# Moving the W1 low-half and b1 folding off the first chunks: low half computed on VectorE from PSUM, b1 matmuls after phase 1, key-side norms one step earlier

A Trainium2 kernel in raw Bass, reviewed for correctness before it was run.

## The reference

~~~python
import numpy as np
import jax
import jax.numpy as jnp
def _softmax(x, axis=-1):
    return jax.nn.softmax(x, axis=axis)
def _gelu(x):
    return jax.nn.gelu(x, approximate=True)
def _silu(x):
    return jax.nn.silu(x)
def _sigmoid(x):
    return jax.nn.sigmoid(x)
def _layernorm(x, axis=-1, eps=1e-05):
    m = jnp.mean(x, axis=axis, keepdims=True)
    v = jnp.var(x, axis=axis, keepdims=True)
    return (x - m) / jnp.sqrt(v + eps)
def _scatter_add(tgt, idx, src, axis=0):
    return tgt.at[idx].add(src)
def _segment_sum(src, seg, n):
    return jax.ops.segment_sum(src, seg, n)
kernel_name = 'mk_xattn_ffn_d1_seqx_r8_70d7e3'
def setup_inputs(seed: int=0):
    np.random.seed(seed)
    _w = jnp.asarray
    def _rec_inputs():
        import jax
        import jax.numpy as jnp
        _rk = jax.random.key(seed)
        x = -0.0003929 + 0.9999 * jax.random.normal(jax.random.fold_in(_rk, 1), (128, 64, 128), jnp.float32)
        _lenS = 64 - jax.random.randint(jax.random.fold_in(_rk, 7), (128,), 0, max(1, 64 // 4) + 1, jnp.int32)
        _lenS2 = 64 - jax.random.randint(jax.random.fold_in(_rk, 8), (128,), 0, max(1, 64 // 4) + 1, jnp.int32)
        _ctx_1024P = jax.random.normal(jax.random.fold_in(_rk, 11), (128, 16, 128), jnp.float32)
        _ctx_1024c = jax.random.dirichlet(jax.random.fold_in(_rk, 511), 0.3 * jnp.ones((16,), jnp.float32), (128, 64))
        _ctx_1024t = jnp.einsum('bsk,bkd->bsd', _ctx_1024c, _ctx_1024P)
        _ctx_1024t = _ctx_1024t * jax.lax.rsqrt(jnp.mean(jnp.square(_ctx_1024t)) + 1e-12) * 0.953939
        ctx_1024 = 2.81802e-05 + 1.00001 * (_ctx_1024t + 0.3 * jax.random.normal(jax.random.fold_in(_rk, 611), (128, 64, 128), jnp.float32))
        return (x, ctx_1024)
    x, ctx_1024 = _rec_inputs()
    def _L0_xattn_setup():
        import jax, jax.numpy as jnp
        import numpy as np
        EPS = 1e-08
        LN_EPS = 1e-05
        def _layernorm(x, g, b):
            mu = jnp.mean(x, axis=-1, keepdims=True)
            var = jnp.var(x, axis=-1, keepdims=True)
            return (x - mu) * jax.lax.rsqrt(var + LN_EPS) * g + b
        def _prob(x):
            x = jnp.tanh(x) * 0.499 + 0.5
            return jnp.clip(x / (jnp.sum(x, axis=-1, keepdims=True) + EPS), EPS)
        key = jax.random.key(seed)
        ks = jax.random.split(key, 8)
        B, N, D = (8, 256, 128)
        H = 4 * D
        s = 0.02
        return {'q': jax.random.normal(ks[0], (B, N, D), jnp.float32), 'k': jax.random.normal(ks[1], (B, N, D), jnp.float32), 'v': jax.random.normal(ks[2], (B, N, D), jnp.float32), 'W_diff': jax.random.normal(ks[3], (D, D), jnp.float32) * s, 'b_diff': jnp.zeros((D,), jnp.float32), 'ln_g': jnp.ones((D,), jnp.float32), 'ln_b': jnp.zeros((D,), jnp.float32), 'W1': jax.random.normal(ks[4], (H, D), jnp.float32) * s, 'b1': jnp.zeros((H,), jnp.float32), 'W2': jax.random.normal(ks[5], (D, H), jnp.float32) * s, 'b2': jnp.zeros((D,), jnp.float32)}
    _L0_xattn_all = _L0_xattn_setup()
    _L0_xattn_in = {k: v for k, v in _L0_xattn_all.items() if k in ('W_diff', 'b_diff', 'ln_g', 'ln_b', 'W1', 'b1', 'W2', 'b2')}
    del _L0_xattn_all
    def _L0_ffn_setup():
        import jax, jax.numpy as jnp
        import numpy as np
        FP8_MAX = 448.0
        SCALE = 1.0
        _FP8_DTYPE = getattr(jnp, 'float8_e4m3fn', jnp.float16)
        def quantize_e4m3(t, scale):
            return jnp.clip(t / scale, -FP8_MAX, FP8_MAX).astype(_FP8_DTYPE)
        key = jax.random.key(seed)
        kx, kw = jax.random.split(key)
        B, N, C, F = (8, 512, 128, 128)
        x = jax.random.normal(kx, (B, N, C), dtype=jnp.float32)
        weight = jax.random.normal(kw, (F, C), dtype=jnp.float32) * 0.02
        bias = jnp.zeros((F,), dtype=jnp.float32)
        return {'x': x, 'weight': weight, 'bias': bias}
    _L0_ffn_all = _L0_ffn_setup()
    _L0_ffn_in = {k: v for k, v in _L0_ffn_all.items() if k in ('weight', 'bias')}
    del _L0_ffn_all
    return {'x': x, 'ctx_1024': ctx_1024, 'L0_xattn_W_diff': _L0_xattn_in['W_diff'], 'L0_xattn_b_diff': _L0_xattn_in['b_diff'], 'L0_xattn_ln_g': _L0_xattn_in['ln_g'], 'L0_xattn_ln_b': _L0_xattn_in['ln_b'], 'L0_xattn_W1': _L0_xattn_in['W1'], 'L0_xattn_b1': _L0_xattn_in['b1'], 'L0_xattn_W2': _L0_xattn_in['W2'], 'L0_xattn_b2': _L0_xattn_in['b2'], 'L0_ffn_weight': _L0_ffn_in['weight'], 'L0_ffn_bias': _L0_ffn_in['bias']}
def reference(x, ctx_1024, L0_xattn_W_diff, L0_xattn_b_diff, L0_xattn_ln_g, L0_xattn_ln_b, L0_xattn_W1, L0_xattn_b1, L0_xattn_W2, L0_xattn_b2, L0_ffn_weight, L0_ffn_bias):
    import jax
    import jax.numpy as jnp
    def _L0_xattn_ref(q, k, v, W_diff, b_diff, ln_g, ln_b, W1, b1, W2, b2):
        import jax, jax.numpy as jnp
        import numpy as np
        EPS = 1e-08
        LN_EPS = 1e-05
        def _layernorm(x, g, b):
            mu = jnp.mean(x, axis=-1, keepdims=True)
            var = jnp.var(x, axis=-1, keepdims=True)
            return (x - mu) * jax.lax.rsqrt(var + LN_EPS) * g + b
        def _prob(x):
            x = jnp.tanh(x) * 0.499 + 0.5
            return jnp.clip(x / (jnp.sum(x, axis=-1, keepdims=True) + EPS), EPS)
        D = q.shape[-1]
        q_prob = _prob(q)
        k_prob = _prob(k)
        log_ratio = jnp.log(q_prob) - jnp.log(k_prob)
        sid = jnp.einsum('bnd,bmd->bnm', q_prob - k_prob, log_ratio)
        sid_sim = -sid
        attn = jax.nn.softmax(sid_sim / D ** 0.5, axis=-1)
        attn_feat = jnp.einsum('bnm,bmd->bnd', attn, v)
        f_diff = (v - attn_feat) @ W_diff.T + b_diff + q
        h = _layernorm(f_diff, ln_g, ln_b)
        mlp = jax.nn.gelu(h @ W1.T + b1, approximate=False) @ W2.T + b2
        out = mlp + f_diff
        return _layernorm(out, ln_g, ln_b)
    def _L0_ffn_ref(x, weight, bias):
        import jax, jax.numpy as jnp
        import numpy as np
        FP8_MAX = 448.0
        SCALE = 1.0
        _FP8_DTYPE = getattr(jnp, 'float8_e4m3fn', jnp.float16)
        def quantize_e4m3(t, scale):
            return jnp.clip(t / scale, -FP8_MAX, FP8_MAX).astype(_FP8_DTYPE)
        B, N, C = x.shape
        x2d = x.reshape(B * N, C)
        x_mat = quantize_e4m3(x2d, SCALE).astype(jnp.float16)
        w_mat = quantize_e4m3(weight, SCALE).astype(jnp.float16)
        out2d = (x_mat @ w_mat.T).astype(jnp.float32) * (SCALE * SCALE)
        out2d = out2d + bias
        return out2d.reshape(B, N, -1)
    x = x + _L0_xattn_ref(_layernorm(x, axis=-1), ctx_1024, ctx_1024, L0_xattn_W_diff, L0_xattn_b_diff, L0_xattn_ln_g, L0_xattn_ln_b, L0_xattn_W1, L0_xattn_b1, L0_xattn_W2, L0_xattn_b2)
    x = x + _L0_ffn_ref(_layernorm(x, axis=-1), L0_ffn_weight, L0_ffn_bias)
    return x
_drawn_inputs = setup_inputs
def setup_inputs(seed=0):
    import zlib
    import numpy as np
    out = dict(_drawn_inputs(seed))
    spreads = {'L0_xattn_b_diff': (0.0, 0.1),
     'L0_xattn_ln_g': (1.0, 0.2),
     'L0_xattn_ln_b': (0.0, 0.1),
     'L0_xattn_b1': (0.0, 0.735),
     'L0_xattn_b2': (0.0, 0.1),
     'L0_ffn_bias': (0.0, 0.1)}
    factors = {}
    for name, (base, spread) in spreads.items():
        noise = np.random.default_rng([zlib.crc32(name.encode()), seed]).standard_normal(out[name].shape)
        drawn = base * np.exp(spread * noise) if base else spread * noise
        out[name] = jnp.asarray(drawn.astype(out[name].dtype))
    for name, factor in factors.items():
        out[name] = (out[name] * factor).astype(out[name].dtype)
    return out
~~~

## The kernel before

This version passed the check below.

Parts that the change does not touch are left out, as marked.

~~~python
from contextlib import ExitStack
import concourse.bass as bass
from concourse import mybir
F32 = mybir.dt.float32
F32R = mybir.dt.float32r
BF16 = mybir.dt.bfloat16
F16 = mybir.dt.float16
F8 = mybir.dt.float8e4
ALU = mybir.AluOpType
ACT = mybir.ActivationFunctionType
AX = mybir.AxisListType
P = 128
LN_EPS = 1e-5
PROB_EPS = 1e-8
TANH_GAIN, TANH_SHIFT = 0.499, 0.5
E4M3FN_MAX = 448.0
E4M3_SAFE = 128.0
class Chunk:
    def __init__(self, half, odd, lag, chunks):
        self.n = 2 * half + (odd - lag)
        self.pair = half + (odd - lag) // 2
        self.buf = (odd - lag) % 2
        self.live = not isinstance(half, int) or 0 <= self.n < chunks
def wait(eng, sem, count):
    if isinstance(count, int) and count <= 0:
        return
    eng.wait_ge(sem, count)
def is_chunk(k, n):
    return isinstance(k.n, int) and k.n == n
def run_steps(eng, chunks, last_lag, step):
# ... lines 31 to 38 left out
def xattn_ffn_kernel(nc, x, ctx_in, W_diff, b_diff, ln_g, ln_b, W1, b1, W2, b2, Wf, bf, out):
    B, S, D = x.shape
    HID = W1.shape[0]
    HB = HID // P
    assert D == P and 2 * S == P
    T = B * S // P
    G = 4
    C = G * D
    NC = T // G
    EPW = 256
# ... lines 49 to 51 left out
    with ExitStack() as ctx:
        def sb(name, shape, dt=F32):
            return ctx.enter_context(nc.sbuf_tensor(name, shape, dt))
        def sem(name):
            return ctx.enter_context(nc.semaphore(name))
        bank = [ctx.enter_context(nc.psum_tensor(f"bank{i}", [P, 512], F32)) for i in range(8)]
        X = sb("X", [P, T * D])
        TQK = sb("TQK", [P, 2 * T * D])
        TQ = TQK[:, 0:T * D]
        TK = TQK[:, T * D:2 * T * D]
        F = sb("F", [P, T * D])
        PV = sb("PV", [P, T * (D + 1)])
        SUM = sb("SUM", [P, 2 * T])
        SUMQ, SUMK = SUM[:, 0:T], SUM[:, T:2 * T]
        NORM = sb("NORM", [P, 2 * T])
        RNORM = sb("RNORM", [P, 2 * T])
        GAINQ = sb("GAINQ", [P, T])
        GAINK = sb("GAINK", [P, T])
        HALFK = sb("HALFK", [P, T])
        SHIFT = sb("SHIFT", [P, T])
        NRATIO = sb("NRATIO", [P, T])
        LRATIO = sb("LRATIO", [P, T])
        VARF = sb("VARF", [P, T])
        RSTDF = sb("RSTDF", [P, T])
# ... lines 76 to 79 left out
        WdT = sb("WdT", [P, D])
        W1h = sb("W1h", [P, HID], F32R)
        W1l = sb("W1l", [P, HID], F32R)
        b1c = sb("b1c", [P, HB])
        b1_raw = sb("b1_raw", [P, HB])
        W2T = sb("W2T", [P, HB * D])
        Wf_raw = sb("Wf_raw", [P, D])
        Wf8 = sb("Wf8", [P, D], F8)
# ... lines 88 to 91 left out
        row_mean = sb("row_mean", [P, 1])
        g_col = sb("g_col", [P, 1])
        b_col = sb("b_col", [P, 1])
        LN_c = sb("LN_c", [P, 4 * C])
        ctx_c = LN_c[:, 0:2 * C]
        q_c = sb("q_c", [P, 2 * C])
        vT_c = sb("vT_c", [P, 2 * C])
        diff_c, dT_c = q_c, vT_c
        lT_c = sb("lT_c", [P, 2 * C])
        E_c = sb("E_c", [P, 2 * C])
        hTh = sb("hTh", [P, 2 * C], F32R)
        hTl = sb("hTl", [P, 2 * C], F32R)
        xstat = sb("xstat", [P, 2 * G * 6])
        xmv = sb("xmv", [P, 2 * G * 2])
        xgap = sb("xgap", [P, 2 * G])
        xvar = sb("xvar", [P, 2 * G])
        xrstd = sb("xrstd", [P, 2 * G])
        nrden = sb("nrden", [P, 2 * G])
        sso = sb("sso", [P, 2 * G])
        ovar = sb("ovar", [P, 2 * G])
        orstd = sb("orstd", [P, 2 * G])
        hid_c = TQ[:, 0:2 * HB * C]
        h_c = q_c
        x1_c = vT_c
        xq_c = ctx_c[:, 0:C // 2].bitcast(F8)
        xqT_c = ctx_c[:, C:2 * C].bitcast(BF16)
        r16_c = LN_c[:, 2 * C:3 * C].bitcast(F16)
        Wd_raw = E_c[:, 0:D]
        W1_raw, W1u = LN_c[:, 2 * C:2 * C + HB * D], LN_c[:, 3 * C:3 * C + HID]
        W2_raw, W1g = lT_c[:, 0:HID], lT_c[:, C:C + HID]
        wq = [SUM[:, :], NORM[:, :], RNORM[:, :]]
        centre = E_c[:, D:2 * D]
        VT_B, P_B = (bank[0], bank[7]), (bank[1], bank[2])
        D_B, L_B, S_B, EP_B = bank[2], bank[3], (bank[4], bank[7]), ((bank[5], bank[6]), (bank[0], bank[1]))
        M1_B, M2_B, HT_B, XQ_B, FF_B = (bank[0], bank[1]), (bank[2], bank[3]), bank[4], bank[5], bank[6]
        def chunk(t, k, width=C):
            return t[:, bass.ds(k.n * width, width)] if not isinstance(k.n, int) else t[:, k.n * width:(k.n + 1) * width]
        def buf(t, k, width=C):
            return t[:, k.buf * width:(k.buf + 1) * width]
        def tile(t, k, i):
            return t[:, k.buf * C + i * D:k.buf * C + (i + 1) * D]
        def tanh_both(k):
            sides = TQK[:, :].rearrange("p (s c) -> p s c", s=2)
            at = k.n * C
            return sides[:, :, bass.ds(at, C)] if not isinstance(at, int) else sides[:, :, at:at + C]
        def ln_tile(side, k, i):
            at = (2 * k.buf + side) * C + i * D
            return LN_c[:, at:at + D]
# ... lines 140 to 156 left out
        wd_in, bd_in, bd_ready, rows_in, w_in, wf_in, consts = sem("wd_in"), sem("bd_in"), sem("bd_ready"), sem("rows_in"), sem("w_in"), sem("wf_in"), sem("consts")
        rows_ready, wd_ps, wd_sb, w_ps, w_sb = (
            sem("rows_ready"), sem("wd_ps"), sem("wd_sb"), sem("w_ps"), sem("w_sb"))
        b1_ps, w_done, wf_step, wf_q, wf_ps, wf_sb, fb_ready, e_zero = (
            sem("b1_ps"), sem("w_done"), sem("wf_step"), sem("wf_q"), sem("wf_ps"), sem("wf_sb"),
            sem("fb_ready"), sem("e_zero"))
        x_in = [sem(f"x_in{i}") for i in range(2)]
        ctx_sem = [sem(f"ctx_in{i}") for i in range(2)]
        x_bn, x_halves, x_terms = sem("x_bn"), sem("x_halves"), sem("x_terms")
        x_var, x_rstd, xb_ready = sem("x_var"), sem("x_rstd"), sem("xb_ready")
        q_ready, qb_ready, pq_ready = sem("q_ready"), sem("qb_ready"), sem("pq_ready")
        tanh_k, tanh_q = sem("tanh_k"), sem("tanh_q")
        vT_ps, vT_sb, P_ps, P_sb = sem("vT_ps"), sem("vT_sb"), sem("P_ps"), sem("P_sb")
# ... lines 170 to 189 left out
        CONSTS = 8
        K_NORM_STEPS = 3
        EARLY = NC - 2
        block = ctx.enter_context(nc.Block())
        @block.sync
        def _(sp):
# ... lines 196 to 203 left out
            sp.dma_start(W1_raw.rearrange("p (j d) -> p j d", d=D),
                         W1.rearrange("(j p) d -> p j d", p=P)).then_inc(w_in, 16)
            sp.dma_start(W2_raw, W2).then_inc(w_in, 16)
            sp.dma_start(g_col[:, :], ln_g.unsqueeze(1), allow_slow_non_contiguous=True).then_inc(w_in, 16)
            sp.dma_start(b_col[:, :], ln_b.unsqueeze(1), allow_slow_non_contiguous=True).then_inc(w_in, 16)
            sp.dma_start(b1_raw[:, :], b1.rearrange("(j p) -> p j", p=P),
                         allow_slow_non_contiguous=True).then_inc(w_in, 16)
            for n in range(2, 4):
                load(Chunk(n // 2, n % 2, 0, NC))
# ... lines 213 to 226 left out
        def _(pool):
# ... lines 228 to 232 left out
            pool.wait_ge(consts, 3)
            pool.tensor_scalar(centre, ident[:, :], -1.0 / D, None, ALU.add).then_inc(consts, 1)
            pool.memset(eps_c[:, :], LN_EPS).then_inc(consts, 1)
            pool.tensor_copy(ident8[:, :], ident[:, :], saturate=False).then_inc(consts, 1)
            pool.memset(half_c[:, :], TANH_SHIFT).then_inc(consts, 1)
            pool.memset(PV[:, :].rearrange("p (t w) -> p t w", w=D + 1)[:, :, D:D + 1], -1.0).then_inc(consts, 1)
            def phase1(at):
                k = at(0)
                if k.live:
                    pool.wait_ge(x_var, k.n + 1)
                    wait(pool, q_ready, k.n - 1)
                    pool.tensor_tensor(buf(xrstd, k, G), buf(xvar, k, G), pow_c[:, :], ALU.pow).then_inc(x_rstd, 1)
                k = at(1)
                if k.live:
                    pool.wait_ge(q_ready, k.n + 1)
                    pool.tensor_tensor(tiles(chunk(F, k)), tiles(buf(q_c, k)), over_tiles(bd_r),
                                       ALU.add).then_inc(qb_ready, 1)
                if is_chunk(k, 2):
                    pool.wait_ge(w_ps, 1)
                    pool.memset(E_c[:, :], 0.0).then_inc(e_zero, 1)
                    pool.wait_ge(w_sb, 1)
                    pool.tensor_tensor(W1l[:, :], W1g, W1h[:, :].bitcast(F32), ALU.subtract).then_inc(w_done, 1)
            pool.wait_ge(bd_ready, 1)
            run_steps(pool, NC, 1, phase1)
            def phase2(at):
                k = at(0)
                if k.live:
                    wait(pool, dT_ps, k.n - 1)
                    if is_chunk(k, 1):
                        pool.wait_ge(tanh_q, NC)
                    pool.tensor_tensor(tiles(buf(diff_c, k)), tiles(chunk(TK, k)),
                                       over_features(per_tile(GAINK, k)), ALU.mult).then_inc(kscaled, 1)
                    pool.wait_ge(kscaled, k.n + 1)
                    if is_chunk(k, 0):
                        pool.wait_ge(shift_ready, 1)
                    pool.tensor_tensor(tiles(buf(diff_c, k)), tiles(buf(diff_c, k)),
                                       over_features(per_tile(SHIFT, k)), ALU.add).then_inc(kpart, 1)
                    pool.tensor_tensor(tiles(chunk(X, k)), tiles(chunk(X, k)), over_tiles(b_r),
                                       ALU.add).then_inc(xb_ready, 1)
            pool.wait_ge(k_norms, K_NORM_STEPS)
            pool.wait_ge(tanh_q, NC - 1)
            run_steps(pool, NC, 0, phase2)
            n = [0]
            def link(ins):
                n[0] += 1
                ins.then_inc(wf_step, 1)
                pool.wait_ge(wf_step, n[0])
            pool.wait_ge(wf_in, 16)
            link(pool.tensor_scalar(wq[0], Wf_raw[:, :], E4M3FN_MAX, -E4M3FN_MAX, ALU.min, ALU.max))
            link(pool.tensor_scalar(wq[1], wq[0], E4M3_SAFE, -E4M3_SAFE, ALU.min, ALU.max))
            link(pool.tensor_copy(Wf8[:, :], wq[1], saturate=False))
            link(pool.tensor_copy(wq[1], Wf8[:, :]))
            link(pool.tensor_scalar(wq[2], wq[0], 0.5, None, ALU.mult))
            link(pool.tensor_copy(Wf8[:, :], wq[2], saturate=False))
            link(pool.tensor_copy(wq[2], Wf8[:, :]))
            link(pool.tensor_scalar(wq[2], wq[2], 2.0, None, ALU.mult))
            link(pool.tensor_tensor(wq[0], wq[0], wq[0], ALU.mult))
            link(pool.tensor_scalar(wq[0], wq[0], E4M3_SAFE * E4M3_SAFE, None, ALU.is_gt))
            link(pool.tensor_tensor(wq[2], wq[2], wq[1], ALU.subtract))
            link(pool.tensor_tensor(wq[2], wq[2], wq[0], ALU.mult))
            pool.tensor_tensor(wq[1], wq[1], wq[2], ALU.add).then_inc(wf_q, 1)
            def phase3(at):
                k = at(2)
                if k.live:
                    pool.wait_ge(ovar_ready, k.n + 1)
                    wait(pool, xn_ready, k.n - 1)
                    pool.tensor_tensor(buf(ovar, k, G), buf(sso, k, G), eps_c[:, :], ALU.add).then_inc(oeps_ready, 1)
                    pool.wait_ge(oeps_ready, k.n + 1)
                    pool.tensor_tensor(buf(orstd, k, G), buf(ovar, k, G), pow_c[:, :], ALU.pow).then_inc(orstd_ready, 1)
                k = at(6)
                if k.live:
                    pool.wait_ge(r16_ready, k.n + 1)
                    pool.wait_ge(x1b_ready, k.n + 1)
                    pool.tensor_tensor(chunk(F, k), buf(r16_c, k), chunk(F, k), ALU.add).then_inc(y_ready, 1)
                k = at(4)
                if k.live:
                    pool.wait_ge(x1_ready, k.n + 1)
                    pool.tensor_tensor(tiles(chunk(F, k)), tiles(buf(x1_c, k)), over_tiles(bf_r),
                                       ALU.add).then_inc(x1b_ready, 1)
                k = at(0)
                if k.live:
                    pool.wait_ge(h_ready, k.n + 1)
                    pool.tensor_tensor(tiles(chunk(F, k)), tiles(chunk(F, k)), over_tiles(b2_r),
                                       ALU.add).then_inc(fb_ready, 1)
                k = at(3)
                if k.live:
# ... lines 319 to 324 left out
        def _(act):
            act.dma_start(Wd_raw, W_diff).then_inc(wd_in, 16)
            act.dma_start(bd_r, b_diff.unsqueeze(0).broadcast_to([P, D])).then_inc(bd_in, 16)
            act.wait_ge(wd_ps, 1)
            act.activation(WdT[:, :], bank[6][:, 0:D], ACT.Copy).then_inc(wd_sb, 1)
            def phase1(at):
                k = at(0)
# ... lines 332 to 339 left out
                    act.activation(buf(vT_c, k), VT_B[k.buf][:, :], ACT.Copy).then_inc(vT_sb, 1)
                k = at(1)
                if k.live:
                    act.wait_ge(P_ps, k.n + 1)
                    if is_chunk(k, 0):
                        act.wait_ge(consts, CONSTS)
                    act.activation(pv_chunk(k), tiles(P_B[k.buf][:, :]), ACT.Copy).then_inc(P_sb, 1)
                k = at(2)
                if k.live:
                    act.wait_ge(q_ready, k.n + 1)
                    for i in range(G):
                        last = act.activation(all_tile(TQ, k, i), tile(q_c, k, i), ACT.Tanh,
                                              accum_out=per_tile(SUMQ, k, i, 1))
                    last.then_inc(tanh_q, 1)
                if is_chunk(k, 0):
                    act.wait_ge(w_ps, 1)
                    act.wait_ge(w_in, 16 * 5)
                    act.activation(W1u, bank[3][:, :], ACT.Copy)
                    act.activation(W1g, bank[3][:, :], ACT.Identity, scale=g_col[:, 0:1])
                    act.activation(W1h[:, :], bank[3][:, :], ACT.Identity, scale=g_col[:, 0:1])
                    act.activation(W2T[:, :], bank[4][:, :], ACT.Copy).then_inc(w_sb, 1)
            run_steps(act, NC, 2, phase1)
            act.preload_act_table_set("natural_log_exp_and_others")
            def f_rstd(start, end):
                cols = slice(start * G, end * G)
                act.wait_ge(fvar_ready, end)
                act.activation(VARF[:, cols], VARF[:, cols], ACT.Ln, bias=eps_c[:, 0:1]).then_inc(fln_ready, 1)
                act.wait_ge(fln_ready, 1 if start == 0 else 2)
                act.activation(RSTDF[:, cols], VARF[:, cols], ACT.Exp, scale=-0.5).then_inc(frstd, 1)
            def phase2(at):
                k = at(0)
                if k.live:
                    wait(act, lr_ready, k.n - 1)
                    wait(act, lT_ps, k.n - 1)
                    act.activation(LN_c[:, k.buf * 2 * C:(k.buf + 1) * 2 * C].rearrange("p (s c) -> p s c", s=2),
                                   tanh_both(k), ACT.Ln, bias=half_c[:, 0:1], scale=TANH_GAIN).then_inc(ln_ready, 1)
                if is_chunk(k, 0):
                    act.wait_ge(nratio_ready, 1)
                    act.activation(LRATIO[:, :], NRATIO[:, :], ACT.Ln).then_inc(lratio, 1)
                k = at(2)
                if k.live:
                    act.wait_ge(s_ps, k.n + 1)
                    wait(act, ep_ps, k.n - 1)
                    for h in range(2):
                        rows_h = slice(h * S, (h + 1) * S)
                        last = act.activation(tiles(buf(E_c, k))[rows_h, :, rows_h],
                                              tiles(S_B[k.buf][:, :])[rows_h, :, rows_h],
                                              ACT.Exp, scale=-float(D) ** -0.5)
                    last.then_inc(e_ready, 1)
                k = at(1)
                if k.live:
# ... lines 391 to 393 left out
                    act.wait_ge(lT_ps, k.n + 1)
                    act.activation(buf(lT_c, k), L_B[:, :], ACT.Copy).then_inc(lT_sb, 1)
                k = at(3)
                if k.live:
                    act.wait_ge(f_ready, k.n + 1)
                    for i in range(G):
                        last = act.activation(all_tile(TK, k, i), all_tile(F, k, i), ACT.Square,
                                              scale=float(D) ** -0.5, accum_out=per_tile(VARF, k, i, 1))
                    last.then_inc(fvar_ready, 1)
                if is_chunk(k, EARLY - 1):
                    f_rstd(0, EARLY)
            act.wait_ge(w_done, 1)
            act.wait_ge(b1_ready, 1)
            act.wait_ge(e_zero, 1)
            run_steps(act, NC, 3, phase2)
            f_rstd(EARLY, NC)
            act.preload_act_table_set("gelu_and_others")
            act.wait_ge(wf_ps, 1)
            act.activation(WfT[:, :], bank[7][:, 0:D], ACT.Copy).then_inc(wf_sb, 1)
            def phase3(at):
                h, m, o, q = at(0), at(1), at(2), at(5)
                def gelu(j):
                    if m.live:
                        act.wait_ge(m1_ps, HB * m.n + (j + 1))
                        if j == 0:
                            wait(act, m2_ps, m.n - 1)
                        act.activation(buf(hid_c, m, HB * C)[:, j * C:(j + 1) * C], M1_B[j % 2][:, :], ACT.Gelu,
                                       bias=b1c[:, j:j + 1]).then_inc(gelu_ready, 1)
                gelu(0)
                gelu(1)
                if h.live:
                    act.wait_ge(hT_ps, h.n + 1)
                    wait(act, m1_ps, HB * (h.n - 1))
                    act.activation(buf(hTh, h), HT_B[:, :], ACT.Copy).then_inc(hi_ready, 1)
                if o.live:
                    act.wait_ge(o_ready, o.n + 1)
                    wait(act, oeps_ready, o.n - 1)
                    for i in range(G):
                        last = act.activation(all_tile(TK, o, i), all_tile(F, o, i), ACT.Square,
                                              scale=float(D) ** -0.5,
                                              accum_out=sso[:, o.buf * G + i:o.buf * G + i + 1])
                    last.then_inc(ovar_ready, 1)
# ... lines 436 to 446 left out
        def _(dve):
            def centre_row(row, steps_before):
                n = steps_before
                dve.tensor_reduce(row_mean[:, :], row, AX.X, ALU.add).then_inc(row_step, 1)
                dve.wait_ge(row_step, n + 1)
                dve.tensor_scalar(row_mean[:, :], row_mean[:, :], 1.0 / D, None, ALU.mult).then_inc(row_step, 1)
                dve.wait_ge(row_step, n + 2)
                return dve.tensor_scalar(row, row, row_mean[:, :], None, ALU.subtract)
            dve.wait_ge(bd_in, 16)
            centre_row(bd_r, 0).then_inc(bd_ready, 1)
            def stats_terms(k, taken, halves):
# ... lines 458 to 460 left out
                dve.wait_ge(taken, k.n + 1)
                dve.tensor_tensor(mv, st[:, :, 1:3], st[:, :, 4:6], ALU.add)
                dve.tensor_tensor(gap, st[:, :, 1], st[:, :, 4], ALU.subtract).then_inc(halves, 1)
            def stats_halves(k, halves, terms):
                mv = xmv[:, k.buf * G * 2:(k.buf + 1) * G * 2].rearrange("p (t s) -> p t s", s=2)
                gap = buf(xgap, k, G)
                dve.wait_ge(halves, k.n + 1)
                dve.scalar_tensor_tensor(out=gap, in0=gap, scalar=0.25, in1=gap, op0=ALU.mult, op1=ALU.mult)
                dve.tensor_scalar(mv[:, :, 1], mv[:, :, 1], 1.0 / D, LN_EPS, ALU.mult, ALU.add)
                dve.tensor_scalar(mv[:, :, 0], mv[:, :, 0], 0.5, None, ALU.mult).then_inc(terms, 1)
            def stats_var(k, terms, done):
                mv = xmv[:, k.buf * G * 2:(k.buf + 1) * G * 2].rearrange("p (t s) -> p t s", s=2)
                dve.wait_ge(terms, k.n + 1)
                dve.tensor_tensor(buf(xvar, k, G), buf(xgap, k, G), mv[:, :, 1], ALU.add).then_inc(done, 1)
            def k_side_norms():
                dve.wait_ge(tanh_k, NC)
                dve.tensor_scalar(NORM[:, T:2 * T], SUMK, TANH_GAIN, TANH_SHIFT * D + PROB_EPS,
                                  ALU.mult, ALU.add).then_inc(k_norms, 1)
                dve.wait_ge(k_norms, 1)
                dve.reciprocal(RNORM[:, T:2 * T], NORM[:, T:2 * T]).then_inc(k_norms, 1)
                dve.wait_ge(k_norms, 2)
                dve.tensor_scalar(GAINK[:, :], RNORM[:, T:2 * T], -TANH_GAIN, None, ALU.mult)
                dve.tensor_scalar(HALFK[:, :], RNORM[:, T:2 * T], TANH_SHIFT, None, ALU.mult).then_inc(k_norms, 1)
            def phase1(at):
                s, q, r = at(0), at(1), at(3)
                if s.live:
                    dve.wait_ge(x_in[s.buf], 16 * (s.pair + 1))
                    for i in range(G):
                        last = dve.bn_stats(xstat[:, (s.buf * G + i) * 6:(s.buf * G + i + 1) * 6], all_tile(X, s, i))
                    last.then_inc(x_bn, 1)
                if r.live:
                    dve.wait_ge(qb_ready, r.n + 1)
                    dve.wait_ge(P_sb, r.n + 1)
                    dve.tensor_tensor(tiles(chunk(F, r)), tiles(chunk(F, r)), pv_chunk(r), ALU.add).then_inc(pq_ready, 1)
                if is_chunk(r, 0):
                    dve.wait_ge(b1_ps, 1)
                    dve.tensor_tensor(b1c[:, :], bank[5][:, 0:HB], b1_raw[:, :], ALU.add).then_inc(b1_ready, 1)
                if is_chunk(r, NC - 2):
                    k_side_norms()
                if s.live:
                    wait(dve, q_ready, s.n - 1)
                    stats_terms(s, x_bn, x_halves)
                    stats_halves(s, x_halves, x_terms)
                    stats_var(s, x_terms, x_var)
                if q.live:
                    dve.wait_ge(x_rstd, q.n + 1)
                    wait(dve, tanh_q, q.n - 1)
                    wait(dve, qb_ready, q.n - 1)
                    for i in range(G):
                        m = (q.buf * G + i) * 2
                        last = dve.tensor_scalar(tile(q_c, q, i), all_tile(X, q, i), xmv[:, m:m + 1],
                                                 xrstd[:, q.buf * G + i:q.buf * G + i + 1], ALU.subtract, ALU.mult)
                    last.then_inc(q_ready, 1)
            run_steps(dve, NC, 3, phase1)
            dve.wait_ge(tanh_q, NC)
            dve.tensor_scalar(NORM[:, 0:T], SUMQ, TANH_GAIN, TANH_SHIFT * D + PROB_EPS,
                              ALU.mult, ALU.add).then_inc(q_norms, 1)
            dve.wait_ge(q_norms, 1)
            dve.reciprocal(RNORM[:, 0:T], NORM[:, 0:T]).then_inc(q_norms, 1)
            dve.wait_ge(q_norms, 2)
            dve.wait_ge(k_norms, K_NORM_STEPS)
            dve.scalar_tensor_tensor(out=SHIFT[:, :], in0=RNORM[:, 0:T], scalar=TANH_SHIFT, in1=HALFK[:, :],
                                     op0=ALU.mult, op1=ALU.subtract).then_inc(shift_ready, 1)
            dve.tensor_tensor(NRATIO[:, :], NORM[:, T:2 * T], RNORM[:, 0:T], ALU.mult).then_inc(nratio_ready, 1)
            dve.tensor_scalar(GAINQ[:, :], RNORM[:, 0:T], TANH_GAIN, None, ALU.mult).then_inc(q_norms, 1)
            dve.wait_ge(q_norms, 3)
            def phase2(at):
                k = at(0)
                if k.live:
                    dve.wait_ge(kpart, k.n + 1)
                    for i in range(G):
                        last = dve.scalar_tensor_tensor(out=tile(diff_c, k, i), in0=all_tile(TQ, k, i),
                                                        scalar=per_tile(GAINQ, k, i, 1),
                                                        in1=tile(diff_c, k, i), op0=ALU.mult, op1=ALU.add)
                    last.then_inc(diff_ready, 1)
                    dve.wait_ge(ln_ready, k.n + 1)
                    for i in range(G):
                        last = dve.scalar_tensor_tensor(out=ln_tile(1, k, i), in0=ln_tile(0, k, i),
                                                        scalar=per_tile(LRATIO, k, i, 1), in1=ln_tile(1, k, i),
                                                        op0=ALU.add, op1=ALU.subtract)
                    last.then_inc(lr_ready, 1)
                k = at(2)
                if k.live:
                    dve.wait_ge(ep_ps, k.n + 1)
                    for hb in range(2):
# ... lines 546 to 550 left out
                    for i in range(G):
                        ep = EP_B[k.buf][i // 2][:, (i % 2) * EPW:(i % 2) * EPW + D]
                        last = dve.scalar_tensor_tensor(out=all_tile(F, k, i), in0=ep,
                                                        scalar=nrden[:, k.buf * G + i:k.buf * G + i + 1],
                                                        in1=all_tile(F, k, i), op0=ALU.mult, op1=ALU.add)
                    last.then_inc(f_ready, 1)
            dve.wait_ge(lratio, 1)
# ... lines 558 to 561 left out
            def phase3(at):
                h, o, x1, q = at(0), at(2), at(3), at(4)
                if h.live:
                    wait(dve, hT_ps, h.n - 1)
                    if is_chunk(h, EARLY):
                        dve.wait_ge(frstd, 2)
                    dve.tensor_tensor(tiles(buf(h_c, h)), tiles(chunk(F, h)), over_features(per_tile(RSTDF, h)),
                                      ALU.mult).then_inc(h_ready, 1)
                if o.live:
                    dve.wait_ge(m2_ps, o.n + 1)
                    dve.wait_ge(fb_ready, o.n + 1)
                    dve.tensor_tensor(chunk(F, o), M2_B[o.buf][:, :], chunk(F, o), ALU.add).then_inc(o_ready, 1)
                if x1.live:
                    dve.wait_ge(orstd_ready, x1.n + 1)
                    for i in range(G):
                        last = dve.scalar_tensor_tensor(out=all_tile(F, x1, i), in0=all_tile(F, x1, i),
                                                        scalar=orstd[:, x1.buf * G + i:x1.buf * G + i + 1],
                                                        in1=g_r, op0=ALU.mult, op1=ALU.mult)
                    last.then_inc(xn_ready, 1)
                    dve.wait_ge(xn_ready, x1.n + 1)
                    wait(dve, x1b_ready, x1.n - 1)
                    wait(dve, xq_ready, x1.n - 1)
                    dve.tensor_tensor(buf(x1_c, x1), chunk(X, x1), chunk(F, x1), ALU.add).then_inc(x1_ready, 1)
                if q.live:
                    wait(dve, xqT_ps, q.n - 1)
# ... lines 587 to 593 left out
                if q.live:
                    for i in range(G):
                        m = (q.buf * G + i) * 2
                        last = dve.tensor_scalar(tile(xq_c, q, i), tile(x1_c, q, i), xmv[:, m:m + 1],
                                                 xrstd[:, q.buf * G + i:q.buf * G + i + 1],
                                                 ALU.subtract, ALU.mult, saturate=False)
                    last.then_inc(xq_ready, 1)
                if x1.live:
                    wait(dve, x1_rstd, x1.n - 1)
                    stats_terms(x1, x1_bn, x1_halves)
                if h.live:
                    dve.wait_ge(hi_ready, h.n + 1)
                    dve.tensor_tensor(buf(hTl, h), HT_B[:, :], buf(hTh, h).bitcast(F32),
                                      ALU.subtract).then_inc(lo_ready, 1)
                if x1.live:
                    stats_halves(x1, x1_halves, x1_terms)
                    stats_var(x1, x1_terms, x1_var)
            dve.wait_ge(xb_ready, NC)
            dve.wait_ge(frstd, 1)
            run_steps(dve, NC, 4, phase3)
        @block.tensor
        def _(pe):
            pe.wait_ge(consts, CONSTS)
            pe.wait_ge(wd_in, 16)
            pe.matmul(bank[6][:, 0:D], Wd_raw, centre, start=True, stop=True).then_inc(wd_ps, 1)
            def phase1(at):
                k = at(1)
                if is_chunk(k, 1):
                    pe.wait_ge(w_in, 16 * 5)
                    for j in range(HB):
                        pe.transpose(bank[3][:, j * D:(j + 1) * D], W1_raw[:, j * D:(j + 1) * D], ident[:, :])
                        last = pe.matmul(bank[4][:, j * D:(j + 1) * D], W2_raw[:, j * D:(j + 1) * D], centre,
                                         start=True, stop=True)
                    last.then_inc(w_ps, 1)
                if is_chunk(k, 2):
                    pe.wait_ge(w_sb, 1)
                    for j in range(HB):
                        last = pe.matmul(bank[5][:, j:j + 1], W1u[:, j * D:(j + 1) * D], b_col[:, :],
                                         start=True, stop=True)
                    last.then_inc(b1_ps, 1)
                if k.live:
                    if is_chunk(k, 0):
                        pe.wait_ge(wd_sb, 1)
                    pe.wait_ge(vT_sb, k.n + 1)
                    wait(pe, P_sb, k.n - 1)
                    for i in range(G):
                        last = pe.matmul(P_B[k.buf][:, i * D:(i + 1) * D], tile(vT_c, k, i), WdT[:, :],
                                         start=True, stop=True)
                    last.then_inc(P_ps, 1)
                k = at(0)
                if k.live:
                    pe.wait_ge(ctx_sem[k.buf], 16 * (k.pair + 1))
                    wait(pe, vT_sb, k.n - 1)
                    for i in range(G):
                        last = pe.transpose(VT_B[k.buf][:, i * D:(i + 1) * D], tile(ctx_c, k, i), ident[:, :])
                    last.then_inc(vT_ps, 1)
            run_steps(pe, NC, 1, phase1)
            def phase2(at):
                k = at(2)
                if k.live:
                    pe.wait_ge(e_ready, k.n + 1)
                    wait(pe, f_ready, k.n - 1)
                    for i in range(G):
                        o = (i % 2) * EPW
                        last = pe.matmul(EP_B[k.buf][i // 2][:, o:o + D + 1], tile(E_c, k, i),
                                         all_tile(PV, k, i, D + 1, D + 1), start=True, stop=True)
                    last.then_inc(ep_ps, 1)
                k = at(1)
                if k.live:
                    pe.wait_ge(dT_sb, k.n + 1)
                    pe.wait_ge(lT_sb, k.n + 1)
                    wait(pe, e_ready, k.n - 1)
                    for i in range(G):
                        last = pe.matmul(S_B[k.buf][:, i * D:(i + 1) * D], tile(lT_c, k, i), tile(dT_c, k, i),
                                         start=True, stop=True)
                    last.then_inc(s_ps, 1)
                k = at(0)
# ... lines 671 to 681 left out
            pe.wait_ge(P_sb, NC)
            pe.wait_ge(w_done, 1)
            run_steps(pe, NC, 2, phase2)
            pe.wait_ge(wf_q, 1)
            pe.wait_ge(e_ready, NC)
            pe.transpose(bank[7][:, 0:D], wq[1], ident[:, :]).then_inc(wf_ps, 1)
            def phase3(at):
                h, m, q = at(0), at(1), at(5)
                def mlp1(j):
                    if m.live:
                        if j == 0:
                            pe.wait_ge(hi_ready, m.n + 1)
                            pe.wait_ge(lo_ready, m.n + 1)
                        wait(pe, gelu_ready, HB * m.n + (j - 1))
                        ps = M1_B[j % 2][:, :]
                        w_hi, w_lo = W1h[:, j * P:(j + 1) * P], W1l[:, j * P:(j + 1) * P]
                        pe.matmul(ps, w_hi, buf(hTh, m), start=True, stop=False)
                        pe.matmul(ps, w_hi, buf(hTl, m), start=False, stop=False)
                        pe.matmul(ps, w_lo, buf(hTh, m), start=False, stop=True).then_inc(m1_ps, 1)
                def mlp2(j):
                    if m.live:
                        if j == 0:
                            wait(pe, o_ready, m.n - 1)
                        pe.wait_ge(gelu_ready, HB * m.n + (j + 1))
                        for i in range(G):
                            last = pe.matmul(M2_B[m.buf][:, i * D:(i + 1) * D],
                                             buf(hid_c, m, HB * C)[:, j * C + i * D:j * C + (i + 1) * D],
                                             W2T[:, j * D:(j + 1) * D], start=(j == 0 and i == 0), stop=(j == HB - 1),
                                             skip_group_check=True)
                        if j == HB - 1:
                            last.then_inc(m2_ps, 1)
                mlp1(0)
# ... lines 714 to 747 left out
_INS = ['x', 'ctx_1024', 'L0_xattn_W_diff', 'L0_xattn_b_diff', 'L0_xattn_ln_g', 'L0_xattn_ln_b', 'L0_xattn_W1',
        'L0_xattn_b1', 'L0_xattn_W2', 'L0_xattn_b2', 'L0_ffn_weight', 'L0_ffn_bias']
def kernel(**inputs):
# ... lines 751 to 756 left out
    for name in _INS:
        a = _np.ascontiguousarray(inputs[name])
        arrays[f"in_{name}_dram"] = a
        args.append(nc.dram_tensor(f"in_{name}_dram", a.shape, _mybir.dt.from_np(a.dtype), kind="ExternalInput").ap())
    shape = arrays["in_x_dram"].shape
    args.append(nc.dram_tensor("out_0_dram", shape, _mybir.dt.float32, kind="ExternalOutput").ap())
# ... lines 763 to 766 left out
~~~

## The change

The change takes weight preparation out of the opening chunks of phase 1. The low half of the split W1 is now one VectorE instruction that reads the transposed W1 from `bank[3]`, scales it by `g_col` and subtracts `W1h`, so the fp32 copy `W1g` and its ScalarE and GpSimd instructions go away. The b1 matmuls and the b1 add move to the gap between phases 1 and 2, and the key-side norms run one step earlier so that GpSimd can enter phase 2 sooner. A wait on `qb_ready` is added ahead of GpSimd's phase 2.

~~~diff
--- before.py
+++ after.py
@@ -117,9 +117,9 @@
         xqT_c = ctx_c[:, C:2 * C].bitcast(BF16)
         r16_c = LN_c[:, 2 * C:3 * C].bitcast(F16)
         Wd_raw = E_c[:, 0:D]
         W1_raw, W1u = LN_c[:, 2 * C:2 * C + HB * D], LN_c[:, 3 * C:3 * C + HID]
-        W2_raw, W1g = lT_c[:, 0:HID], lT_c[:, C:C + HID]
+        W2_raw = lT_c[:, 0:HID]
         wq = [SUM[:, :], NORM[:, :], RNORM[:, :]]
         centre = E_c[:, D:2 * D]
         VT_B, P_B = (bank[0], bank[7]), (bank[1], bank[2])
         D_B, L_B, S_B, EP_B = bank[2], bank[3], (bank[4], bank[7]), ((bank[5], bank[6]), (bank[0], bank[1]))
@@ -249,10 +249,8 @@
                                        ALU.add).then_inc(qb_ready, 1)
                 if is_chunk(k, 2):
                     pool.wait_ge(w_ps, 1)
                     pool.memset(E_c[:, :], 0.0).then_inc(e_zero, 1)
-                    pool.wait_ge(w_sb, 1)
-                    pool.tensor_tensor(W1l[:, :], W1g, W1h[:, :].bitcast(F32), ALU.subtract).then_inc(w_done, 1)
             pool.wait_ge(bd_ready, 1)
             run_steps(pool, NC, 1, phase1)
             def phase2(at):
                 k = at(0)
@@ -269,8 +267,9 @@
                                        over_features(per_tile(SHIFT, k)), ALU.add).then_inc(kpart, 1)
                     pool.tensor_tensor(tiles(chunk(X, k)), tiles(chunk(X, k)), over_tiles(b_r),
                                        ALU.add).then_inc(xb_ready, 1)
             pool.wait_ge(k_norms, K_NORM_STEPS)
+            pool.wait_ge(qb_ready, NC)
             pool.wait_ge(tanh_q, NC - 1)
             run_steps(pool, NC, 0, phase2)
             n = [0]
             def link(ins):
@@ -354,9 +353,8 @@
                 if is_chunk(k, 0):
                     act.wait_ge(w_ps, 1)
                     act.wait_ge(w_in, 16 * 5)
                     act.activation(W1u, bank[3][:, :], ACT.Copy)
-                    act.activation(W1g, bank[3][:, :], ACT.Identity, scale=g_col[:, 0:1])
                     act.activation(W1h[:, :], bank[3][:, :], ACT.Identity, scale=g_col[:, 0:1])
                     act.activation(W2T[:, :], bank[4][:, :], ACT.Copy).then_inc(w_sb, 1)
             run_steps(act, NC, 2, phase1)
             act.preload_act_table_set("natural_log_exp_and_others")
@@ -491,13 +489,14 @@
                 if r.live:
                     dve.wait_ge(qb_ready, r.n + 1)
                     dve.wait_ge(P_sb, r.n + 1)
                     dve.tensor_tensor(tiles(chunk(F, r)), tiles(chunk(F, r)), pv_chunk(r), ALU.add).then_inc(pq_ready, 1)
-                if is_chunk(r, 0):
-                    dve.wait_ge(b1_ps, 1)
-                    dve.tensor_tensor(b1c[:, :], bank[5][:, 0:HB], b1_raw[:, :], ALU.add).then_inc(b1_ready, 1)
-                if is_chunk(r, NC - 2):
+                if is_chunk(r, NC - 3):
                     k_side_norms()
+                    dve.wait_ge(w_sb, 1)
+                    dve.scalar_tensor_tensor(out=W1l[:, :], in0=bank[3][:, :], scalar=g_col[:, 0:1],
+                                             in1=W1h[:, :].bitcast(F32), op0=ALU.mult,
+                                             op1=ALU.subtract).then_inc(w_done, 1)
                 if s.live:
                     wait(dve, q_ready, s.n - 1)
                     stats_terms(s, x_bn, x_halves)
                     stats_halves(s, x_halves, x_terms)
@@ -523,8 +522,10 @@
                                      op0=ALU.mult, op1=ALU.subtract).then_inc(shift_ready, 1)
             dve.tensor_tensor(NRATIO[:, :], NORM[:, T:2 * T], RNORM[:, 0:T], ALU.mult).then_inc(nratio_ready, 1)
             dve.tensor_scalar(GAINQ[:, :], RNORM[:, 0:T], TANH_GAIN, None, ALU.mult).then_inc(q_norms, 1)
             dve.wait_ge(q_norms, 3)
+            dve.wait_ge(b1_ps, 1)
+            dve.tensor_tensor(b1c[:, :], bank[5][:, 0:HB], b1_raw[:, :], ALU.add).then_inc(b1_ready, 1)
             def phase2(at):
                 k = at(0)
                 if k.live:
                     dve.wait_ge(kpart, k.n + 1)
@@ -624,14 +625,8 @@
                         pe.transpose(bank[3][:, j * D:(j + 1) * D], W1_raw[:, j * D:(j + 1) * D], ident[:, :])
                         last = pe.matmul(bank[4][:, j * D:(j + 1) * D], W2_raw[:, j * D:(j + 1) * D], centre,
                                          start=True, stop=True)
                     last.then_inc(w_ps, 1)
-                if is_chunk(k, 2):
-                    pe.wait_ge(w_sb, 1)
-                    for j in range(HB):
-                        last = pe.matmul(bank[5][:, j:j + 1], W1u[:, j * D:(j + 1) * D], b_col[:, :],
-                                         start=True, stop=True)
-                    last.then_inc(b1_ps, 1)
                 if k.live:
                     if is_chunk(k, 0):
                         pe.wait_ge(wd_sb, 1)
                     pe.wait_ge(vT_sb, k.n + 1)
@@ -647,8 +642,12 @@
                     for i in range(G):
                         last = pe.transpose(VT_B[k.buf][:, i * D:(i + 1) * D], tile(ctx_c, k, i), ident[:, :])
                     last.then_inc(vT_ps, 1)
             run_steps(pe, NC, 1, phase1)
+            pe.wait_ge(w_sb, 1)
+            for j in range(HB):
+                last = pe.matmul(bank[5][:, j:j + 1], W1u[:, j * D:(j + 1) * D], b_col[:, :], start=True, stop=True)
+            last.then_inc(b1_ps, 1)
             def phase2(at):
                 k = at(2)
                 if k.live:
                     pe.wait_ge(e_ready, k.n + 1)
~~~

## The check

The check is the build for the chip, then a run in the instruction-level simulator with its race detector on. The run must end, and the outputs must be finite and agree with the reference within bounds. The ways it can end:

A. it passes
B. a data race: two accesses to the same memory (SBUF, PSUM or DRAM) that nothing orders, a PSUM bank conflict among them
C. a semaphore race: a wait that different increments can meet, or an increment or clear that is not ordered with a wait and can change what the wait sees
D. deadlock or hang: instructions wait on each other for ever, whether the build finds the cycle, the simulator stops, or the run times out
E. NaN or inf turns up in an output or on the way
F. wrong values: finite, but they differ from the reference by more than the check allows
G. a read of memory that was never written or still holds another tile's data, or an access out of bounds
H. the build refuses the kernel: no space, an operand or instruction that the hardware rules do not allow, or a check of the builder such as low-precision accumulation
I. the chip stops the program with an error

## The review, before the run

The sizes are T = 64, G = 4, C = 512, NC = 16 and HB = 4.

**`bank[3]` lives much longer (most risk).** PE writes it once, beside the `w_ps` matmuls at step 2. ACT reads it for `W1u` and `W1h`, then increments `w_sb`. DVE now reads it at step 16 after `dve.wait_ge(w_sb, 1)`.
- Phase 1 otherwise writes banks 0 and 7 (`VT_B`), 1 and 2 (`P_B`), and 4, so nothing disturbs it.
- The next writer is `L_B` in PE phase 2, behind `pe.wait_ge(w_done, 1)`. DVE now makes that increment on the instruction that reads the bank. Ordered.

**`W1l` inputs and form.** `W1h` is covered by `w_sb`. `g_col` is covered because ACT passed `act.wait_ge(w_in, 16 * 5)` before `w_sb`.
- `op0=mult, op1=subtract` gives bank·g − W1h, the old value.
- There is one PSUM input, an fp32 [P,1] scalar, and an F32R output. DVE already writes F32R in `hTl` and already uses this PSUM form for `ep`.

**`bank[5]` and `W1u`.** The b1 matmuls follow phase 1 and `pe.wait_ge(w_sb, 1)`.
- `W1u` is `LN_c[:, 3C:4C]`. Its next writer is ACT's phase-2 Ln of chunk 1, and ACT first passes `act.wait_ge(b1_ready, 1)`, which DVE gives after `b1_ps`.
- `bank[5]` is next written by the chunk-0 `EP_B` matmul. That waits on `e_ready`, which ACT can only give after the same `b1_ready` wait.
- `b_col` and `b1_raw` reach PE through its `w_in` wait, and DVE through `b1_ps`.

**GpSimd entry to phase 2.** Chunk 0 writes `diff_c` buffer 0, which is `q_c` buffer 0, last read by GpSimd's own add for chunk 14.
- The old `k_norms` sat after DVE's `qb_ready` ≥ 15. It now sits after ≥ 14, which leaves the chunk-14 read unproven.
- The new `pool.wait_ge(qb_ready, NC)` closes this for both buffers.
- ACT's reads are closed by `tanh_q` ≥ 15 for chunk 0 and `tanh_q` ≥ NC for chunk 1.
- `X` is safe to modify: GpSimd passed `q_ready` ≥ 16 in phase 1. `GAINK` precedes the third `k_norms` increment.

**GpSimd's lost `w_sb` wait.** It served only `W1l`. The `E_c` memset still has `w_ps`, after PE's last read of `centre`.

**Deadlock.** `is_chunk(r, NC - 3)` falls at step 16, half 8. The lag-0 chunk there would be 16, so this step must be unrolled and the test is taken.
- DVE then waits for `tanh_k` 16, given at ACT step 15. Reaching that needs `q_ready` 13 from step 14, and DVE has already given 15.
- Afterwards DVE gives `q_ready` 16, ACT finishes `tanh_q` 16, and DVE proceeds to b1.
- PE reaches the b1 matmuls on phase-1 results alone. ACT's phase-2 gates (`w_done`, `b1_ready`, `e_zero`) need nothing from ACT phase 2. No cycle.

**Counts.** `w_done`, `b1_ps`, `b1_ready` and `w_sb` are each incremented once by one engine and awaited at 1. `qb_ready` ends at 16, and `k_norms` still reaches 3 before the users of `GAINK` and `HALFK` go on.

**Key-side norms earlier.** `SUMK` is complete at `tanh_k` 16. ACT's remaining accumulations go to `SUMQ`, which is different columns.

**PSUM flags.** Each b1 column is one matmul with `start=True`. The Trainium skill's "PSUM — Partial Sum Buffer" says a start clears written-bits and not data, so the four columns coexist.

**Freed space.** `W1g` in `lT_c` has no remaining visible use.

**Numerics.** The product is rounded to fp32 and the F32R high half is subtracted, so the split is as accurate as before.

The place that deserves the least trust is GpSimd's earlier entry to phase 2, where ordering once inherited from a later DVE step had to be restored. The explicit waits cover every buffer it writes there.

A 91%, B 4%, C 1%, D 1%, E 0.5%, F 1%, G 0.5%, H 1%, I 0%.
Forecast: A

## The result

The version passed the check.

## An earlier try

An earlier version of this change failed with a data race:

~~~text
RaceCondition: Single-core race (core 0)
WRITE(q_c) without proper synchronization with prior op READ(q_c) which is Pool instruction #45, but this WRITE is only synchronized with Pool instructions through #44.
Prior Instruction I-218 :  PL TensorTensor out=[dt.float32@F_set:R[Pool_tmp_223][[8192, 128], [1, 512]]] in=[dt.float32@q_c_set:[[1024, 128], [1, 512]], dt.float32@rows_set:[[640, 128], [0, 4], [1, 128]]] op=AluOpType.add  update:S[qb_ready]++1
Current Instruction I-231 :  PL TensorTensor wait:S[tanh_q]>=15 out=[dt.float32@q_c_set:[[1024, 128], [1, 512]]] in=[dt.float32@TQK_set+8192:[[16384, 128], [1, 512]], dt.float32@GAINK_set:[[64, 128], [1, 4], [0, 128]]] op=AluOpType.mult  update:S[kscaled]++1
~~~

From that version to this one:

~~~diff
--- before.py
+++ after.py
@@ -262,18 +262,19 @@
                                        over_features(per_tile(GAINK, k)), ALU.mult).then_inc(kscaled, 1)
                     pool.wait_ge(kscaled, k.n + 1)
                     if is_chunk(k, 0):
                         pool.wait_ge(shift_ready, 1)
                     pool.tensor_tensor(tiles(buf(diff_c, k)), tiles(buf(diff_c, k)),
                                        over_features(per_tile(SHIFT, k)), ALU.add).then_inc(kpart, 1)
                     pool.tensor_tensor(tiles(chunk(X, k)), tiles(chunk(X, k)), over_tiles(b_r),
                                        ALU.add).then_inc(xb_ready, 1)
             pool.wait_ge(k_norms, K_NORM_STEPS)
+            pool.wait_ge(qb_ready, NC)
             pool.wait_ge(tanh_q, NC - 1)
             run_steps(pool, NC, 0, phase2)
             n = [0]
             def link(ins):
                 n[0] += 1
                 ins.then_inc(wf_step, 1)
                 pool.wait_ge(wf_step, n[0])
             pool.wait_ge(wf_in, 16)
             link(pool.tensor_scalar(wq[0], Wf_raw[:, :], E4M3FN_MAX, -E4M3FN_MAX, ALU.min, ALU.max))
~~~

## Which parts matter

Each of these was run through the same check:

- the change without its part at lines 495 to 500 (from `if is_chunk(r, 0):`) of the kernel before: deadlocked ("DeadlockException: Deadlock detected! / simulate(): machine quiescent with 6 timeline(s) still parked — deadlock: /   core 0 I-1665: parked on SemWait { wait: SyncWait { sync_type: semaphore, id: 112, ant_name: Some("b1_ps"), wait_mode: sem_ge_imm, wait_value: Some(1), wait_reg: None }, receive_overhead_ns: 7 }")
- the change without its part at lines 628 to 651 (from `if is_chunk(k, 2):`) of the kernel before: passed the check

## Why

The version passed, and three other runs bear on it: an earlier try and two runs with a part left out.

**`q_c` buffer 0 on GpSimd.** The earlier try decides this place. In it only `pool.wait_ge(k_norms, K_NORM_STEPS)` and `pool.wait_ge(tanh_q, NC - 1)` stood between GpSimd's phase 1 and its phase 2.

- Phase 2 of chunk 0 writes `diff_c` buffer 0, which is `q_c` buffer 0. The last GpSimd reader of that buffer is the phase-1 add of chunk 14, the last even chunk of 16.
- Before the change, `k_side_norms()` ran at r = NC - 2 = 14, after DVE's `dve.wait_ge(qb_ready, r.n + 1)` with value 15. That proved the chunk-14 add complete.
- At r = NC - 3 = 13 the wait is only for 14.
- `pool.wait_ge(q_ready, k.n + 1)` with value 16 proves the chunk-15 pow, because DVE's chunk-15 `q_c` write waits for `x_rstd` 16. In GpSimd's code that pow comes just before the chunk-14 add. This fits "only synchronized with Pool instructions through #44", with the read at #45.
- `pool.wait_ge(qb_ready, NC)` restores the order. Being on the same engine does not give it: the checker reported two Pool instructions.
- Buffer 1 was also covered another way. Chunk 0 waits for `shift_ready`, which DVE gives only after `qb_ready` 16.

**Where DVE waits for `b1_ps`.** The run that kept the old DVE lines deadlocked, with I-1665 parked on `b1_ps`.

- In code order, the waiter is DVE inside phase 1, under `is_chunk(r, 0)` at step 3. The holder is PE, whose b1 matmuls come after `run_steps(pe, NC, 1, phase1)`.
- At step 3 DVE stands before its chunk-2 `q_ready`, so `q_ready` is 2. ACT needs 3 at step 4 and stops, PE stops inside phase 1 too, on the ctx load of chunk 5, and the matmuls are never reached.
- That variant also has no increment of `w_done`, so later waits on it could not have been met. The printed line names only `b1_ps`, one of six parked timelines. It does not name the engine, but the shown code has `b1_ps` waits only on DVE.
- In the passing version DVE's wait stands after its own phase 1.

**The PE move.** With the two PE hunks left out, the b1 matmuls stay in PE's phase 1 and the check passes. The move is not needed for correctness once DVE waits late. DVE's move without PE's holds; PE's without DVE's does not.

**`bank[3]` until the `W1l` instruction.** ACT's reads come before `w_sb`, and DVE reads behind `dve.wait_ge(w_sb, 1)`. PE passes `pe.wait_ge(w_done, 1)` before phase 2, where `L_B` is this bank. Dropping that wait was not run; ACT's own `act.wait_ge(w_done, 1)` and DVE's program order may also hold the `L_B` write back, and the PE lines that write `L_B` are left out.

**`W1u` and `bank[5]`.** ACT's `act.wait_ge(b1_ready, 1)` stands before its phase 2, so its Ln cannot overwrite `W1u` early, nor `e_ready` let the `EP_B` matmul into `bank[5]` early. Removing it is not run.

**Values.** `op0=ALU.mult`, `op1=ALU.subtract` gives bank·g minus `W1h`, as before. Swapping the subtraction would negate the correction (not run).

The evidence does not settle whether the change is faster. Nor does it show the error margin of the split.

## On a chip

The Trainium skill's "PSUM — Partial Sum Buffer" says two engines that touch one bank and quadrant at once raise an error on the chip, even when both only read. Here `w_sb` keeps ACT's reads of `bank[3]` ahead of DVE's, but no run shown was on a chip. The rounding of the F32R split and the time gained on hardware rest on nothing shown.

## The review in hindsight

The review was right. The deciding step was: "The old `k_norms` sat after DVE's `qb_ready` ≥ 15. It now sits after ≥ 14, which leaves the chunk-14 read unproven." It then tied the repair to `pool.wait_ge(qb_ready, NC)`, and named GpSimd's earlier entry to phase 2 as the place that deserves the least trust. The earlier try failed exactly there, on `q_c`, with that one wait missing.

Two points are thinner than they read. It says the new wait closes the gap "for both buffers"; buffer 1 was already covered by `shift_ready`, through DVE's later wait for `qb_ready` 16. The deadlock argument takes `tanh_k` 16 as "given at ACT step 15", although the increment is not in the shown lines; the pass is consistent with it.

The review checked that PE reaches the b1 matmuls on phase-1 results alone. It did not spell out that DVE's `b1_ps` wait could not stay at step 3 once they had moved. The left-out run hung on a `b1_ps` wait.

## What to carry to other kernels

When a signal is given one step earlier, list everything that was ordered only because the old step stood behind another wait. Recount each of those waits with numbers, including accesses on the same engine, since the checker reported two Pool instructions as a race here. When a producer moves behind a loop, check every wait for it that stands inside a loop feeding the producer: if the producer's loop needs anything given after that wait, the engines park on each other.
